# A change to a kernel

A Trainium2 kernel in raw Bass. Each change is traced through the code before it is run; then its result is given, and at the end why.

## The inputs

The reference program's inputs, by name, type and shape:

~~~text
x: float32 [6250, 128]
src: int32 [106250]
dst: int32 [106250]
edge_attr_20: float32 [106250, 20]
edge_weight: float32 [106250]
L0_gnn_W: float32 [128, 128]
L0_gnn_b: float32 [128]
L0_gnn_gamma: float32 [128]
L0_gnn_beta: float32 [128]
L1_gnn_W_in2f: float32 [128, 128]
L1_gnn_W_f1: float32 [128, 20]
L1_gnn_b_f1: float32 [128]
L1_gnn_W_f2: float32 [128, 128]
L1_gnn_b_f2: float32 [128]
L1_gnn_W_o1: float32 [128, 128]
L1_gnn_b_o1: float32 [128]
L1_gnn_W_o2: float32 [128, 128]
L1_gnn_b_o2: float32 [128]
L2_gnn_theta_w: float32 [4, 128, 128]
L2_gnn_theta_b: float32 [4, 128]
L2_gnn_phi_w: float32 [4, 128, 128]
L2_gnn_phi_b: float32 [4, 128]
L3_gnn_W1: float32 [128, 128]
L3_gnn_b1: float32 [128]
L3_gnn_W2: float32 [128, 128]
L3_gnn_b2: float32 [128]
~~~

## The kernel

This version passes the check below. Parts that the changes do not touch are left out, as marked.

~~~python
import concourse.bass as bass
from concourse import mybir
from contextlib import ExitStack
P = 128
N = 6250
E = 106250
F = 128
K_ATTR = 20
NT = -(-N // P)
N_PAD = NT * P
GROUP = 7
SIZES = [6] * 7 + [5, 2]
STARTS = [sum(SIZES[:g]) for g in range(len(SIZES))]
NG = len(SIZES)
GN = GROUP * P
UNROLL = 32
HALF = 16
T = -(-E // (P * UNROLL)) * UNROLL
ITERS = T // UNROLL
E_PAD = P * T
FULL = E // T
REST = E - FULL * T
SLOTS = 32
BUFS = 4
SPAN = BUFS * HALF
ROUNDS = T // SPAN
QUAD = 4
CQ = HALF // QUAD
ACCS = 4
TB = -(-T // P)
BLOCK = 32
BLOCKS = T // BLOCK
BIG = 1.0e38
EPS = 1e-5
ALPHA = 0.01
SMU_S = 2.0 ** 0.5 * 2.5 * (1 - ALPHA)
SMU_G = (1 - ALPHA) / SMU_S
ROW_SUM = E_PAD
ROW_MAX = E_PAD + 1
LAYERS = 4
KA = QUAD * K_ATTR + 1
NW = 5 + 2 * LAYERS
COLS = 32
OWN = 28
BATCH = (COLS - OWN) * P
LAST = T // COLS - 1
LATE = HALF + QUAD
CHUNKS = 7
PART = NT // CHUNKS
SPREAD = 32
LOW = 4
SOLO = HALF - 1
# ... lines 53 to 59 stand in the diff
def pieces(n, per):
    return [(t, min(per, n - t)) for t in range(0, n, per)]
def gnn_kernel(nc, x, src, dst, edge_attr, edge_weight, w0, b0, gamma, beta, w_in2f, w_f1, b_f1,
               w_f2, b_f2, w_o1, b_o1, w_o2, b_o2, theta_w, theta_b, phi_w, phi_b, w1, b1, w2, b2, out):
    f32, i32, u32, bf16 = mybir.dt.float32, mybir.dt.int32, mybir.dt.uint32, mybir.dt.bfloat16
    i16 = mybir.dt.int16
    ALU = mybir.AluOpType
    ACT = mybir.ActivationFunctionType
    ds = bass.ds
    ctx = ExitStack()
    with ctx:
        def sb(name, shape, dt=f32):
            return ctx.enter_context(nc.sbuf_tensor(name, shape, dt))
        def dram(name, shape, dt=f32):
            return nc.dram_tensor(name, shape, dt, kind="Internal").ap()
        cleared = []
        def sem(name, phase=True):
            s = ctx.enter_context(nc.semaphore(name))
            if phase:
                cleared.append(s)
            return s
        def wait(eng, s, value):
            if not isinstance(value, int) or value > 0:
                eng.wait_ge(s, value)
        def hold(eng, s, value):
            if not isinstance(value, int) or value > 0:
                eng.wait_ge(s, value)
                if not isinstance(value, int):
                    eng.sem_inc(held[eng.engine], 1)
        table = dram("table", (N_PAD, F))
        run_rows = dram("run_rows", (E_PAD + 2, F))
        fill_rows = dram("fill_rows", (E_PAD + N_PAD, F))
        attr_pad = dram("attr_pad", (E_PAD, K_ATTR))
        src_rows = dram("src_rows", (2, T * P), bf16)
        src_keys = dram("src_keys", (T * P,), i16)
        x_rows = dram("x_rows", (N_PAD, F))
        solo_rows = dram("solo_rows", (T // COLS, P), i32)
        carry_rows = [dram(f"carry_rows{k}", (N_PAD + P, F)) for k in range(2)]
        dst_blocks = dram("dst_blocks", (P * BLOCKS + 1, BLOCK))
        acc_dram = [dram(f"acc{k}", (N_PAD + P, F)) for k in range(ACCS)]
        run_view = run_rows[0:E_PAD, :].rearrange("(p t) f -> p (t f)", t=T)
        fill_view = fill_rows[0:E_PAD, :].rearrange("(p t) f -> p (t f)", t=T)
        XF = sb("XF", [P, NT * F])
        TF = sb("TF", [P, NT * F])
        X = XF[:, :].rearrange("p (t f) -> p t f", t=NT)
        TBL = TF[:, :].rearrange("p (t f) -> p t f", t=NT)
        BASE = sb("BASE", [P, NT, F])
        HT = BASE[:, :, :].rearrange("p a b -> p (a b)")
        blank = HT[:, 0:HALF * F]
        KEEP = sb("KEEP", [P, T])
        RESET = sb("RESET", [P, T])
# ... lines 111 to 122 left out
        zeros = Z[:, 0:HALF * F]
        neutral = sb("neutral", [2, F])
        no_node = sb("no_node", [1, BLOCK])
        WORK = sb("WORK", [P, 4 * HALF * F])
        RUN = WORK[:, :].rearrange("p (b t f) -> p b t f", b=BUFS, t=HALF)
        CARRY = WORK[:, 4 * HALF * F - NT * F:].rearrange("p (t f) -> p t f", f=F)
        FILL = WORK[:, 2 * HALF * F:].rearrange("p (h t f) -> p h t f", h=2, t=HALF)
# ... lines 130 to 155 left out
        stage = sb("stage", [P, BUFS, HALF], i32)
        G = Z[:, HALF * F:HALF * F + 8 * F].rearrange("p (a f) -> p a f", f=F)
# ... lines 158 to 168 left out
        WT = sb("WT", [P, 2, F])
# ... lines 170 to 174 left out
        WE = sb("WE", [P, LAYERS, 2 * F])
# ... lines 176 to 193 left out
        TOT = sb("TOT", [P, 2, QUAD * F])
        S = sb("S", [P, 2 * HALF * P // 2])
        SROW = S[0:2, :].bitcast(bf16).rearrange("p (h n) -> p h n", h=2)
        SOLO_I = rowb[0:1, 0:2, :].bitcast(i32)
        PIECES = [v.bitcast(bf16).rearrange("p (t f) -> p t f", t=NT)
                  for v in (XF[:, 0:NT * F // 2], XF[:, NT * F // 2:NT * F], Z[:, :])]
        OHOT = TF[:, 0:2 * PART * BATCH // 2].bitcast(bf16).rearrange("p (s k e) -> p s k e", s=2, k=PART)
        KEYS = S[:, 0:NT * SPREAD // 2]
        KEYS_I = S[:, 0:NT * SPREAD // 2].bitcast(i16).rearrange("p (t e) -> p t e", t=NT)
        EKEYS_I = AF[:, 0:BATCH].bitcast(i16).rearrange("p (h e) -> p h e", h=2)
        EKEYS = AF[:, 0:BATCH].bitcast(bf16).rearrange("p (h e) -> p h e", h=2)
        banks = [ctx.enter_context(nc.psum_tensor(f"bank{i}", [P, 1024], f32)) for i in range(4)]
        def gsl(g, first=0, n=None):
            a = STARTS[g] + first
            return slice(a, a + (SIZES[g] if n is None else n))
        def group_rows(ap, g):
            return ap[0:N_PAD, :].rearrange("(p t) f -> p t f", t=NT)[:, gsl(g), :]
        def bank(i, n=1):
            return banks[i // 2][:, i % 2 * 512:(i % 2 + n) * 512]
        KW = PART * SPREAD // 2
        assert LOW * KW <= 512 and (CHUNKS - LOW) * KW <= 512
# ... lines 215 to 225 left out
        staged, reduced = sem("staged"), sem("reduced")
        stored = [sem(f"stored{i}") for i in range(BUFS)]
# ... lines 228 to 237 left out
        held = {e.engine: sem(f"held_{n}") for n, e in (("sp", nc.sync), ("pool", nc.gpsimd), ("act", nc.scalar))}
# ... lines 239 to 246 left out
        keys_in = [sem(f"keys_in{i}") for i in range(2)]
        onehot, oh_used = sem("onehot"), sem("oh_used")
        solo_in = sem("solo_in")
        solo_sp, solo_act = sem("solo_sp"), sem("solo_act")
        e_copied, e_turned = sem("e_copied"), sem("e_turned")
        x_saved = sem("x_saved")
        x_back, tbl_back, carry_in = ([sem(f"{n}{g}") for g in range(NG)] for n in ("x_back", "tbl_back", "carry_in"))
        landed = [sem(f"landed{i}", phase=False) for i in range(SLOTS)]
# ... lines 255 to 260 left out
        assert cleared[-1].num - cleared[0].num + 1 == len(cleared)
        class Total:
            gathers = [0] * SLOTS
            rows = [0, 0]
            patches = 0
        total = Total()
        def clear():
            with nc.Block() as block:
                @block.sync
                def _(sp):
                    sp.sem_clear(range(cleared[0].num, cleared[-1].num + 1))
        class Steps:
            def __init__(self, eng, s):
                self.eng, self.s, self.n = eng, s, 0
# ... lines 275 to 277 left out
            def join(self):
                wait(self.eng, self.s, self.n)
# ... lines 280 to 282 left out
        with nc.Block() as block:
            @block.gpsimd
            def _(pool):
# ... lines 286 to 292 left out
                st.did(pool.iota(iota_pi[:], [[1, 1]], base=0, channel_multiplier=1))
                st.did(pool.iota(iota_i[:], [[1, P]], base=0, channel_multiplier=0))
                st.join()
                pool.affine_select(out=ident[:], in_=ones[:], compare_op=ALU.is_equal, fill=0.0,
                                   base=0, pattern=[[-1, P]], channel_multiplier=1)
                pool.affine_select(out=lower[:], in_=ones[:], compare_op=ALU.is_ge, fill=0.0,
                                   base=0, pattern=[[-1, P]], channel_multiplier=1)
                pool.affine_select(out=upper[:], in_=ones[:], compare_op=ALU.is_ge, fill=0.0,
                                   base=0, pattern=[[1, P]], channel_multiplier=-1)
            @block.vector
            def _(dve):
# ... lines 304 to 306 left out
                dve.memset(no_node[:], float(2 * N_PAD))
# ... lines 308 to 313 left out
            def _(sp):
# ... lines 315 to 330 left out
            def _(act):
# ... lines 332 to 351 left out
        with nc.Block() as block:
            @block.tensor
            def _(pe):
# ... lines 355 to 360 left out
                for l in range(LAYERS):
                    for k, first in ((4 + l, True), (4 + LAYERS + l, False)):
                        m = nc.tensor.matmul(bank(5)[:, l * F:(l + 1) * F], ones[0:1, :], rowb[:, k, :],
                                             start=first, stop=not first)
                m.then_inc(pe_done, 1)
            @block.scalar
            def _(act):
                for k in range(NW):
                    act.wait_ge(pe_done, k + 1)
                    p = bank(k % 4)[:, 0:F]
                    if k < 2:
                        last = act.copy(WT[:, k, :], p)
                    elif k in (2, 4):
                        g, lin = (WF2G, WF2L) if k == 2 else (WO2G, WO2L)
                        act.activation(g[:], p, ACT.Copy, scale=SMU_G)
                        last = act.activation(lin[:], p, ACT.Copy, scale=ALPHA)
                    elif k == 3:
                        last = act.copy(WO1[:], p)
                    else:
                        which, l = divmod(k - 5, LAYERS)
                        last = act.copy(WE[:, l, 0:F] if which == 0 else BASE[:, l, :], p)
                    last.then_inc(cp_done, 1)
                act.wait_ge(pe_done, NW + 1)
                act.copy(bias_o2[:], bank(4)[:, 0:F])
                act.copy(bias_g[:, :, :].rearrange("p a b -> p (a b)"), bank(4)[:, F:3 * F])
                act.copy(bias_e[:, :, :].rearrange("p a b -> p (a b)"), bank(5))
                act.activation(cols[:, 5:6], cols[:, 4:5], ACT.Copy, scale=SMU_S)
            @block.gpsimd
            def _(pool):
# ... lines 390 to 393 left out
                pool.affine_select(out=G[:, 0, :], in_=ones[:], compare_op=ALU.is_equal, fill=0.0,
                                   base=1, pattern=[[-1, P]], channel_multiplier=1)
                pool.affine_select(out=G[:, 1, :], in_=ones[:], compare_op=ALU.is_ge, fill=0.0,
                                   base=1 - P, pattern=[[-1, P]], channel_multiplier=1)
            @block.sync
            def _(sp):
# ... lines 400 to 406 left out
            def _(dve):
# ... lines 408 to 438 left out
                st.did(dve.tensor_single_scalar(seg[:, 0:1], iota_p[:], float(N_PAD), ALU.add))
                st.did(dve.tensor_single_scalar(SCAT[:], SRCF[:], float(ONE), ALU.add))
                st.did(dve.tensor_copy(cont_cols[:, 0, :], seg[:, 2:3].to_broadcast([P, P])))
                st.did(dve.tensor_copy(cont_cols[:, 1, :], seg[:, 1:2].to_broadcast([P, P])))
# ... lines 443 to 456 left out
        assert first_free + TB * P <= 4 * (T + 8)
        srct = SRC_T[:, 0:2 * TB * P].rearrange("t (k b p) -> t k b p", k=2, b=TB)
        KEY_T = WORK[:, 9 * (T + 8):9 * (T + 8) + TB * P // 2].bitcast(i16)
        assert 9 * (T + 8) + TB * P // 2 <= 4 * HALF * F
# ... lines 461 to 499 left out
        def copy_turned(act, g, b):
            act.wait_ge(turned, g + 1)
            wait(act, projected, g - 1)
            for t, n in pieces(SIZES[g], 4):
                i = act.copy(FT[:, g % 2, t * P:(t + n) * P], bank(b + t // 4)[:, 0:n * P])
            i.then_inc(turned_sb, 1)
        def store_table(sp):
            for g in range(NG):
                sp.wait_ge(table_ready, g + 1)
                sp.dma_start(group_rows(table, g), TBL[:, gsl(g), :]).then_inc(table_out, 16)
# ... lines 510 to 512 left out
        with nc.Block() as block:
            @block.vector
            def _(dve):
                st = Steps(dve, order_v)
                le, tile, upto, last, first, has, root, node = (tmpn[:, k, :] for k in range(8))
                dve.tensor_tensor(ohl, iota_bf[:, :].unsqueeze(1).to_broadcast([P, BLOCKS, P]),
                                  LOB[:, BLOCK - 1:T:BLOCK].unsqueeze(2).to_broadcast([P, BLOCKS, P]),
                                  ALU.is_equal).then_inc(hot, 1)
                dve.tensor_tensor(ohh, iota_bf[:, 0:NT].unsqueeze(1).to_broadcast([P, BLOCKS, NT]),
                                  HIB[:, BLOCK - 1:T:BLOCK].unsqueeze(2).to_broadcast([P, BLOCKS, NT]),
# ... lines 523 to 568 left out
                st.then(dve.tensor_copy(first, bank(7)[:, 0:NT]))
                dve.tensor_tensor(deg[:], last_pad[:, 1:NT + 1], first, ALU.subtract).then_inc(cp_done, 1)
# ... lines 571 to 577 left out
                for g in range(NG):
                    dve.wait_ge(ht_turned, g + 1)
                    for t, n in pieces(SIZES[g], 4):
                        i = dve.tensor_tensor(TBL[:, gsl(g, t, n), :],
                                              bank(2 + 2 * (g % 2) + t // 4)[:, 0:n * P]
                                              .rearrange("p (t f) -> p t f", f=F),
                                              dinv[:, gsl(g, t, n)].unsqueeze(2).to_broadcast([P, n, F]), ALU.mult)
                    i.then_inc(table_ready, 1)
                st.then(dve.tensor_single_scalar(last, last_pad[:, 1:NT + 1], -1.0, ALU.add))
                dve.wait_ge(src_turned, 3 * TB)
                st.then(dve.tensor_single_scalar(seg[:, 3:4], iota_p[:], float(N_PAD), ALU.add))
                st.did(dve.tensor_scalar(SCAT[:], SRCF[:], seg[:, 3:4], None, ALU.subtract))
                for o, row in ((idx_sum, ROW_SUM), (idx_max, ROW_MAX)):
                    st.then(dve.tensor_single_scalar(le, last, -float(row), ALU.add))
                    st.then(dve.tensor_tensor(le, le, has, ALU.mult))
                    st.then(dve.tensor_single_scalar(le, le, float(row), ALU.add))
                    st.then(dve.tensor_copy(o[:], le))
                st.then(dve.tensor_single_scalar(node, node, float(E_PAD), ALU.add))
                st.then(dve.tensor_tensor(le, first, node, ALU.subtract))
# ... lines 597 to 604 left out
            def _(pe):
# ... lines 606 to 634 left out
                nc.tensor.transpose(bank(1)[0:T // COLS, 0:P], SRCF[:, SOLO:T:COLS], ident[:]).then_inc(src_turned, 1)
# ... lines 636 to 656 left out
            def _(act):
# ... lines 658 to 663 left out
                for g in range(NG):
# ... lines 665 to 670 left out
                    for k in range(3 * TB):
# ... lines 672 to 674 left out
                        act.copy(srct[0:w, which, b, :] if which < 2 else keyt[0:w, b, :], bank(1)[0:w, 0:P]).then_inc(src_sb, 1)
                    act.wait_ge(src_turned, 3 * TB + 1)
                    act.copy(carried[0:T // COLS, :].bitcast(i32), bank(1)[0:T // COLS, 0:P]).then_inc(src_sb, 1)
# ... lines 678 to 688 left out
                act.copy(W1Q[:, :, :].rearrange("k q f -> k (q f)"), bank(0)[0:KA, :])
                act.copy(W21Q[:, :, :].rearrange("k q f -> k (q f)"), bank(1)[0:KA, :])
            @block.gpsimd
            def _(pool):
                pool.iota(KEYS_I, [[1, NT], [0, SPREAD]], base=ONE, channel_multiplier=NT)
                pool.wait_ge(blocks_ready, 1)
                pool.wait_ge(blocks_out, 32)
                for k, tiles in enumerate(splits):
# ... lines 697 to 700 left out
                    total.rows[k] += 16 * len(tiles)
            @block.sync
            def _(sp):
# ... lines 704 to 722 left out
                for k in range(ACCS):
                    rows = acc_dram[k].rearrange("(p t) f -> p (t f)", p=P)
                    for a, w in pieces((NT + 1) * F, HALF * F):
                        store(rows[:, a:a + w], zeros[:, 0:w])
                rows = carry_rows[0].rearrange("(p t) f -> p (t f)", p=P)
                for a, w in pieces((NT + 1) * F, HALF * F):
                    store(rows[:, a:a + w], zeros[:, 0:w])
                sp.wait_ge(src_sb, 3 * TB + 1)
                store(solo_rows[:, :], carried[0:T // COLS, :].bitcast(i32))
                rows = src_keys.rearrange("(t p) -> t p", p=P)
# ... lines 733 to 750 left out
        def whole_rows(dve, st, g, base, index, back):
            s = g % 2
            if "table" in back:
# ... lines 754 to 756 left out
            dve.wait_ge(rows_landed[s], base[s] + 16 * sum(SIZES[s:g + 1:2]))
# ... lines 758 to 760 left out
        def update(block, index, base, post, norm_x, weights, finish, before, scatter=False, save=False, back=()):
# ... lines 762 to 773 left out
            def _(pool):
# ... lines 775 to 788 left out
            def _(dve):
                st = Steps(dve, order_v)
                before["dve"](dve, st)
                def front(g):
                    s = g % 2
                    whole_rows(dve, st, g, base, index, back)
# ... lines 795 to 800 left out
                        node_scale(dve, st, g)
                for g in range(NG + lag):
                    if g < NG:
                        front(g)
                    if g >= lag and on_v is not None:
                        dve.wait_ge(projected, g - lag + 1)
                        on_v(dve, g - lag)
            @block.scalar
            def _(act):
                before["act"](act)
                def rows(g):
                    if on_a is not None:
                        act.wait_ge(projected, g + 1)
                        on_a(act, g)
                if norm_x:
                    for g in range(NG + 2):
                        if 1 <= g <= NG:
                            copy_turned(act, g - 1, 0)
                        if g < NG:
                            node_norm(act, g)
                        if g >= 2:
                            rows(g - 2)
                else:
                    for g in range(NG):
                        copy_turned(act, g, 0)
                        rows(g)
            @block.tensor
            def _(pe):
                before["pe"](pe)
                for g in range(NG):
                    pe.wait_ge(feat_ready if norm_x else rows_used, g + 1)
                    wait(pe, turned_sb, g)
                    turn_features(pe, g, 0).then_inc(turned, 1)
                    pe.wait_ge(turned_sb, g + 1)
                    wait(pe, table_ready, g - 1 if len(weights) == 1 else g)
                    if on_v is not None and on_a is not None:
                        wait(pe, based, g)
                    for k, weight in enumerate(weights):
                        for t in range(SIZES[g]):
                            first = 2 + 2 * (k if len(weights) > 1 else g % 2)
                            m = nc.tensor.matmul(bank(first + t // 4)[:, t % 4 * F:(t % 4 + 1) * F],
                                                 FT[:, g % 2, t * P:(t + 1) * P], weight,
                                                 start=True, stop=True)
                    m.then_inc(projected, 1)
            @block.sync
            def _(sp):
                before["sp"](sp)
                if save:
                    for g in range(NG):
                        save_x(sp, g, rows_used)
                store_table(sp)
# ... lines 852 to 880 stand in the diff
                def body(it, first=False):
                    for j in range(SPAN):
                        b, k = j // HALF, j % HALF
                        if k == 0:
                            c = it * BUFS + b
# ... lines 886 to 892 stand in the diff
                            .then_inc(landed[j % SLOTS], 16)
                for it in range(ROUNDS):
                    body(it, first=it == 0)
                for b in range(BUFS):
                    pool.wait_ge(stored[b], stored_all[b])
            def carry_out(pool):
                pool.wait_ge(cp_done, 2)
                pool.indirect_dma_start(carry_dram, table_row(carry_dram, idx_carry[:]), carried[:], None)\
                    .then_inc(patched, 16)
            def carry_clear(pool):
                for g in range(NG):
                    pool.wait_ge(carry_in[g], 16)
                pool.indirect_dma_start(carry_dram, table_row(carry_dram, idx_carry[:]), unset[:], None)\
                    .then_inc(patched, 16)
                wait(pool, patched, pbase + 32)
            def act_part(act):
# ... lines 909 to 937 stand in the diff
                    if g < NG:
                        wait(act, split_low, g - 2)
                        for t, n, ps in rest_banks(g):
                            act.copy(ps, TBL[:, gsl(g, t, n), :])
                        act.copy(PIECES[0][:, gsl(g), :], TBL[:, gsl(g), :]).then_inc(split, 1)
                    if g > 0:
                        act.wait_ge(rest, g)
# ... lines 945 to 953 stand in the diff
                if fill:
                    dve.memset(blank, 0.0).then_inc(blanked, 1)
                st.did(dve.tensor_copy(bank(6)[:, 0:LOW * KW], KEYS[:, 0:LOW * KW]))
                st.did(dve.tensor_copy(bank(7)[:, 0:(CHUNKS - LOW) * KW], KEYS[:, LOW * KW:CHUNKS * KW]))
                st.join()
                for g in range(NG + 1):
                    if g < NG:
                        dve.wait_ge(split, g + 1)
                        for t, n, ps in rest_banks(g):
                            i = dve.tensor_tensor(ps, ps, PIECES[0][:, gsl(g, t, n), :], ALU.subtract)
                        i.then_inc(rest, 1)
                    if g > 0:
                        dve.wait_ge(split_mid, g)
                        dve.wait_ge(rest, g)
                        for t, n, ps in rest_banks(g - 1):
# ... lines 969 to 982 stand in the diff
                def body(it, first=False, last=False):
                    for j in range(SPAN):
                        b, k = j // HALF, j % HALF
                        h, slot = j // COLS, j % COLS
# ... lines 987 to 1011 stand in the diff
                dve.wait_ge(pe_done, 1)
                st.then(dve.tensor_tensor(carry_t[:, 0, 1:P], bank(0)[:, 0:P - 1],
                                          (CONT_R if maximum else CONT)[:, 1:P],
                                          ALU.add if maximum else ALU.mult))
                dve.tensor_tensor_scan(carry_t[:, 1, :], (CHAIN_R if maximum else CHAIN)[:],
                                       carry_t[:, 0, :], neutral_value, op0, op1).then_inc(cp_done, 1)
                dve.wait_ge(pe_done, 2)
                dve.tensor_copy(carried[:], bank(1)[:, 0:P]).then_inc(cp_done, 1)
# ... lines 1020 to 1035 stand in the diff
                                                     OHOT[:, ((h + 1) * CHUNKS + c) % 2, k, :],
                                                     start=c + k + n == 0,
# ... lines 1038 to 1052 stand in the diff
                nc.tensor.transpose(bank(1)[:, 0:P], carry_t[:, 1, :], ident[:]).then_inc(pe_done, 1)
                pe.wait_ge(cp_done, 2)
            def sp_part(sp):
                def store(c, b, first, n):
# ... lines 1057 to 1076 stand in the diff
                    if "x" in back:
                        sp.dma_start(X[:, gsl(g), :], group_rows(x_rows, g)).then_inc(x_back[g], 16)
# ... lines 1079 to 1086 stand in the diff
                                .then_inc(zeroed[b % 2], 16)
                        if last and b == BUFS - 1:
                            for first, n in tail:
# ... lines 1090 to 1104 stand in the diff
                    sp.dma_start(CARRY[:, gsl(g), :], group_rows(carry_dram, g)).then_inc(carry_in[g], 16)
                    if g > 0:
                        restore(g)
                for b in range(BUFS):
                    sp.wait_ge(stored[b], stored_all[b])
                    if fill:
                        sp.wait_ge(zeroed[b % 2], 16 * ITERS)
            return {"pool": pool_part, "act": act_part, "dve": dve_part, "pe": pe_part, "sp": sp_part,
                    "carry_out": carry_out, "carry_clear": carry_clear}
        def layer(maximum, index, post, norm_x, weights, finish, scatter=False, back=(), save=False):
            before = passing(maximum, total.patches, scatter, back)
            base = list(total.rows)
            with nc.Block() as block:
                update(block, index, base, post, norm_x, weights, finish, before, scatter, save, back)
            clear()
            for k in range(SLOTS):
                total.gathers[k] += 16 * turns(k)
            total.patches += 32
            for s in range(2):
                total.rows[s] += 16 * sum(SIZES[s::2])
        def post_gcn(bias):
            def post(dve, st, g, s):
                rows = NR[:, s, 0:SIZES[g], :]
                st.then(dve.tensor_tensor(rows, rows, TBL[:, gsl(g), :], ALU.add))
                st.then(dve.tensor_tensor(rows, rows, per_node(g), ALU.mult))
                if bias is None:
                    return dve.scalar_tensor_tensor(X[:, gsl(g), :], rows, 0.0, X[:, gsl(g), :],
                                                    ALU.max, ALU.add)
                return dve.tensor_tensor(FE[:, s, 0:SIZES[g], :], rows,
                                         bias_g[:, bias, :].unsqueeze(1).to_broadcast([P, SIZES[g], F]), ALU.add)
            return post
        def per_node(g):
            return dinv[:, gsl(g)].unsqueeze(2).to_broadcast([P, SIZES[g], F])
        def products(g, b=None):
            b = 2 + 2 * (g % 2) if b is None else b
            for t, n in pieces(SIZES[g], 4):
                yield t, n, bank(b + t // 4)[:, 0:n * F].rearrange("p (t f) -> p t f", f=F)
        def plain_rows(act, g):
            for t, n, ps in products(g):
                i = act.copy(TBL[:, gsl(g, t, n), :], ps)
            i.then_inc(table_ready, 1)
        def gcn_rows(dve, g):
            for t, n, ps in products(g):
                i = dve.tensor_tensor(TBL[:, gsl(g, t, n), :], ps,
                                      dinv[:, gsl(g, t, n)].unsqueeze(2).to_broadcast([P, n, F]), ALU.mult)
            i.then_inc(table_ready, 1)
        def edgeconv_rows(bias, theta_bank=2, phi_bank=4):
            def on_v(dve, g):
                for t, n, ps in products(g, phi_bank):
                    i = dve.tensor_tensor(BASE[:, gsl(g, t, n), :], ps,
                                          bias.unsqueeze(1).to_broadcast([P, n, F]), ALU.add)
                i.then_inc(based, 1)
            def on_a(act, g):
                for t, n, ps in products(g, theta_bank):
                    i = act.copy(TBL[:, gsl(g, t, n), :], ps)
                i.then_inc(table_ready, 1)
            return on_v, on_a
        layer(False, idx_sum, post_gcn(None), True, [WT[:, 1, :]], (None, plain_rows), scatter=True,
              back=("table", "x"))
        QI = UNROLL // QUAD
        attr_view = attr_pad.rearrange("(p t) k -> p (t k)", t=T)
        with nc.Block() as block:
            @block.gpsimd
            def _(pool):
                pool.indirect_dma_start(HX[:, 2 * QUAD - 1, :], None, table,
                                        bass.IndirectOffsetOnAxis(first_dst[:].bitcast(u32), 0))\
                    .then_inc(patched, 16)
                def body(it):
                    for j in range(UNROLL):
                        h, a = j // HALF, j % ACCS
                        n = it * (16 * UNROLL // ACCS) + 16 * (j // ACCS)
                        hold(pool, added[a], n)
                        if j % QUAD == 0:
                            hold(pool, totalled, it * QI + j // QUAD + 1)
                        pool.indirect_dma_start(
                            acc_dram[a],
                            bass.IndirectOffsetOnAxis(stage[:, h, j % HALF:j % HALF + 1].bitcast(u32), 0),
                            TOT[:, j // QUAD % 2, a * F:(a + 1) * F], None, compute_op=ALU.add).then_inc(added[a], 16)
                body(0)
                with pool.Fori(1, ITERS) as it:
# ... lines 1185 to 1188 left out
            def _(sp):
                def fill(c, h, part, used):
                    n = HALF // 2
                    hold(sp, expanded, used)
                    sp.dma_start(FILL[:, h, part * n:(part + 1) * n, :].rearrange("p t f -> p (t f)"),
                                 fill_view[:, ds((c * HALF + part * n) * F, n * F)]).then_inc(fill_in[h], 16)
                def body(it):
                    for h in range(2):
                        c = it * 2 + h
                        fill(c, h, 0, (c - 2) * HALF + HALF // 2)
                        hold(sp, attr_turned, (c - 1) * CQ)
                        sp.dma_start(AT[:, h, :, 0:KA - 1],
                                     attr_view[:, ds(c * HALF * K_ATTR, HALF * K_ATTR)]
                                     .rearrange("p (q k) -> p q k", q=CQ)).then_inc(attr_in[h], 16)
                        hold(sp, spread, (c - 1) * CQ)
                        sp.dma_start(SROW[:, h, :], src_rows[:, ds(c * HALF * P, HALF * P)])\
                            .then_inc(rows_in[h], 16)
                        fill(c, h, 1, (c - 1) * HALF)
                body(0)
                with sp.Fori(1, ITERS) as it:
                    body(it)
            @block.tensor
            def _(pe):
# ... lines 1212 to 1253 left out
                def body(it, first=False, last=False):
                    for q in range(QI):
                        if not last or q + 2 < QI:
                            turn(it, q + 2)
                            spread_src(it, q + 2)
                        if not last or q + 1 < QI:
                            hide(it, q + 1)
                        filters(it, q)
                        if not first or q > 0:
# ... lines 1263 to 1271 left out
                body(0, first=True)
                with pe.Fori(1, ITERS - 1) as it:
                    body(it)
                body(ITERS - 1, last=True)
                sum_same(ITERS - 1, QI - 1)
            @block.scalar
            def _(act):
                def copy_attr(it, q):
# ... lines 1280 to 1282 left out
                    act.copy(ATT[:, q % 4, :], bank(0)[0:KA, 0:P]).then_inc(attr_sb, 1)
# ... lines 1284 to 1289 left out
                def copy_totals(it, q):
# ... lines 1291 to 1295 left out
                    act.copy(TOT[:, q % 2, :], bank(1)).then_inc(totalled, 1)
# ... lines 1297 to 1302 left out
                def body(it, first=False, last=False):
                    for q in range(QI):
                        if not last or q + 2 < QI:
                            copy_attr(it, q + 2)
                        if not last or q + 1 < QI:
                            gelu(it, q + 1)
                        if not first or q > 0:
# ... lines 1310 to 1317 left out
                body(0, first=True)
                with act.Fori(1, ITERS - 1) as it:
                    body(it)
                body(ITERS - 1, last=True)
                copy_totals(ITERS - 1, QI - 1)
            @block.vector
            def _(dve):
                dve.wait_ge(patched, total.patches + 16)
                def expand(it, q):
                    n = it * QI + q
                    h = q // CQ % 2
                    for j in range(QUAD):
# ... lines 1330 to 1334 left out
                        dve.scalar_tensor_tensor(HX[:, s, :], HX[:, s - 1 if s else 2 * QUAD - 1, :],
                                                 KEEP[:, ds(t, 1)], FILL[:, h, k, :], ALU.mult, ALU.add)\
# ... lines 1337 to 1340 left out
                        dve.scalar_tensor_tensor(SAME[:, q % 4, j, :],
                                                 bank(6 + q % 2)[:, j * P:(j + 1) * P], SRCF[:, ds(t, 1)],
                                                 lower[:], ALU.is_equal, ALU.mult,
                                                 accum_out=rank[:, q % 4, j:j + 1]).then_inc(compared, 1)
                def pick_firsts(it, q):
# ... lines 1346 to 1348 left out
                    dve.scalar_tensor_tensor(pick[:, q % 4, :], rank[:, q % 4, :], 1.0,
                                             SCAT[:, ds(n * QUAD, QUAD)], ALU.is_equal, ALU.mult)\
                        .then_inc(picked, 1)
                def message(it, q):
# ... lines 1353 to 1356 left out
                    for j in range(QUAD):
                        dve.scalar_tensor_tensor(MSG[:, q % 2, j, :],
                                                 bank(4 + q % 2)[:, j * F:(j + 1) * F],
                                                 WEIGHT[:, ds(n * QUAD + j, 1)], HX[:, q % 2 * QUAD + j, :],
                                                 ALU.mult, ALU.mult).then_inc(messaged, 1)
                def body(it, last=False):
                    for q in range(QI):
                        if not last or q + 1 < QI:
                            expand(it, q + 1)
                        message(it, q)
                        if not last or q + 1 < QI:
# ... lines 1368 to 1371 left out
                with dve.Fori(1, ITERS - 1) as it:
                    body(it)
                body(ITERS - 1, last=True)
        clear()
        total.patches += 16
# ... lines 1377 to 1386 left out
        linear_part = TOT[:, :, :].rearrange("p a (b f) -> p (a b) f", f=F)
        on_v, on_a = edgeconv_rows(bias_e[:, 0, :], 6, 0)
        with nc.Block() as block:
            @block.gpsimd
            def _(pool):
                pool.iota(KEYS_I, [[1, NT], [0, SPREAD]], base=ONE, channel_multiplier=NT)
            @block.sync
            def _(sp):
                def table_rows(g):
                    save_x(sp, g, var_ready)
                    sp.wait_ge(table_ready, g + 1)
                    sp.dma_start(group_rows(table, g), TBL[:, gsl(g), :]).then_inc(table_out, 16)
# ... lines 1399 to 1411 left out
            def _(dve):
# ... lines 1413 to 1421 left out
                for g in range(NG + 2):
                    if g + 1 < NG:
                        sums(g + 1)
                    if 1 <= g <= NG:
# ... lines 1426 to 1433 left out
                        st.then(dve.tensor_tensor(X[:, gsl(a), :], X[:, gsl(a), :], bias_o2[:, :].unsqueeze(1)
                                                  .to_broadcast([P, SIZES[a], F]), ALU.add))
# ... lines 1436 to 1442 left out
            def _(pe):
                for g in range(NG + 2):
# ... lines 1445 to 1461 left out
                    if g >= 2:
# ... lines 1463 to 1465 left out
                        for k, first in enumerate((6, 0)):
                            for t in range(SIZES[b]):
                                m = nc.tensor.matmul(bank(first + t // 4)[:, t % 4 * F:(t % 4 + 1) * F],
# ... lines 1469 to 1480 left out
            def _(act):
                for g in range(NG + 2):
                    s = g % 2
                    if g < NG:
                        act.wait_ge(agg_turned, g + 1)
                        for t, n in pieces(SIZES[g], 4):
                            i = act.copy(NR[:, s, t:t + n, :].rearrange("p t f -> p (t f)"),
# ... lines 1488 to 1508 left out
        layer(False, idx_sum, post_gcn(0), False, [W12[:, 1, :]], (gcn_rows, None), back=("table",))
        last = passing(False, total.patches, back=("table", "x"))
        base = list(total.rows)
        with nc.Block() as block:
            @block.gpsimd
            def _(pool):
                last["pool"](pool)
                for g in range(NG):
                    run_ends(pool, idx_sum, g)
                    if g == 0:
                        last["carry_out"](pool)
            @block.vector
            def _(dve):
                st = Steps(dve, order_v)
                last["dve"](dve, st)
                for g in range(NG):
                    s = g % 2
                    rows = NR[:, s, 0:SIZES[g], :]
                    whole_rows(dve, st, g, base, idx_sum, ("table", "x"))
                    st.then(dve.tensor_tensor(rows, rows, TBL[:, gsl(g), :], ALU.add))
                    st.then(dve.tensor_tensor(rows, rows, per_node(g), ALU.mult))
                    st.then(dve.tensor_tensor(rows, rows, bias_g[:, 1, :].unsqueeze(1)
                                              .to_broadcast([P, SIZES[g], F]), ALU.add))
                    dve.tensor_tensor(X[:, gsl(g), :], X[:, gsl(g), :], rows, ALU.add).then_inc(rows_used, 1)
            @block.scalar
            def _(act):
                last["act"](act)
            @block.tensor
            def _(pe):
                last["pe"](pe)
            @block.sync
            def _(sp):
                last["sp"](sp)
# ... lines 1542 to 1565 left out
~~~

## The check

Each version is built for the chip and then run in the instruction-level simulator with its race detector on. The run must end, and the outputs must be finite and agree with the reference within bounds. A version can fail by a data race, a semaphore race, a deadlock, NaN or inf, wrong values, a read of memory that it has not written, or a refusal by the build. The simulator fills memory that was never written with NaN and refuses most reads of bytes that still belong to an earlier tile.

## Change 1, to the kernel above

~~~diff
--- before.py
+++ after.py
@@ -53,7 +53,7 @@
 SHARE = P // 2
 REGS = 16
 ONE = 0x3F80
-assert T % SPAN == 0 and SPAN == 2 * SLOTS
+assert T % SPAN == 0 and SPAN == 2 * SLOTS and ROUNDS % 2 == 1
 assert SPAN == 2 * COLS and COLS == SLOTS and PART * CHUNKS == NT and QUAD * CHUNKS <= OWN < COLS
 assert ONE + N_PAD < 0x7F00 and BATCH % SPREAD == 0
 assert sum(SIZES) == NT and max(SIZES) <= GROUP and T % BLOCK == 0 and E < E_PAD
@@ -852,29 +852,22 @@
                 sp.wait_ge(table_out, 16 * NG)
                 if save:
                     sp.wait_ge(x_saved, 16 * NG)
+        def own(batch):
+            return LATE if batch == ROUNDS - 1 else OWN
+        def taken(it, h, slot):
+            return it > 0 and h == 1 and own(it) <= slot < own(it) + COLS - OWN
+        def landings(it, h, slot):
+            return sum(not taken(i, k, slot) for i in range(it + 1) for k in range(2) if (i, k) <= (it, h))
         def turns(k):
-            if k == SOLO:
-                return T // COLS - (ROUNDS - 1)
-            return T // COLS - (LATE <= k < LATE + COLS - OWN) if k < OWN else 2
+            return sum(not taken(it, h, k) for it in range(ROUNDS) for h in range(2))
         def passing(maximum, pbase, fill=False, back=()):
             base = list(total.gathers)
-            def alone(eng, regs, first, n, s):
-                for a in range(first, first + n, REGS):
-                    eng.reg_load(regs, SOLO_I[0:1, 0, a:a + REGS])
-                    for k in range(REGS):
-                        row = eng.snap(regs[k], min_val=0, max_val=N_PAD - 1)
-                        eng.dma_start(RUN[a + k:a + k + 1, 0, SOLO, :], table[ds(row, 1), :]).then_inc(s, 16)
             scale = RESET if maximum else KEEP
             op0, op1 = (ALU.add, ALU.max) if maximum else (ALU.mult, ALU.add)
             neutral_value = -BIG if maximum else 0.0
             carry_dram = carry_rows[1 if maximum else 0]
             tail = ((0, 8), (8, 6), (14, 2))
             stored_all = [16 * ROUNDS] * (BUFS - 1) + [16 * (ROUNDS - 1 + len(tail))]
-            def own(m):
-                return LATE if m == LAST else OWN
-            def taken(it, h, slot):
-                m = it * 2 + h
-                return m > 0 and own(m) <= slot < own(m) + COLS - OWN
             def rest_banks(g):
                 return products(g, 2 * (g % 3))
             def pool_part(pool):
@@ -886,7 +879,7 @@
                             wait(pool, staged, c + 1)
                             wait(pool, stored[b], it * 16)
                             wait(pool, reduced, (c - 1) * HALF)
-                        if taken(it, j // COLS, j % COLS) or j == SOLO and not first:
+                        if taken(it, j // COLS, j % COLS):
                             continue
                         pool.indirect_dma_start(RUN[:, b, k, :], None, table,
                                                 table_row(table, stage[:, b, k:k + 1]))\
@@ -909,29 +902,18 @@
                 def indices(c, b):
                     wait(act, reduced, (c - BUFS + 1) * HALF)
                     act.copy(stage[:, b, :], SRCF[:, c * HALF:(c + 1) * HALF]).then_inc(staged, 1)
-                def rows_out(m, h):
-                    act.wait_ge(oh_used, m * CHUNKS)
-                    wait(act, e_turned, m - 1)
-                    act.copy(TOT[:, h, 0:BATCH], bank(2 + h)[:, 0:BATCH]).then_inc(e_copied, 1)
-                regs = [act.alloc_register(f"row_act{total.patches}_{k}") for k in range(REGS)]
-                def solo(it, h):
-                    if h == 0:
-                        hold(act, solo_in, it * 16 + 16)
-                        hold(act, stored[0], it * 16 + 16)
-                        hold(act, reduced, it * SPAN + HALF + 1)
-                        alone(act, regs, SHARE, REGS, solo_act)
-                    else:
-                        alone(act, regs, SHARE + REGS, P - SHARE - REGS, solo_act)
-                def mixed(it, first=False, last=False):
-                    for h in range(1 if first else 0, 2):
+                def rows_out(batch):
+                    act.wait_ge(oh_used, batch * CHUNKS)
+                    wait(act, e_turned, batch - 1)
+                    act.copy(TOT[:, batch % 2, 0:BATCH], bank(2 + batch % 2)[:, 0:BATCH]).then_inc(e_copied, 1)
+                def mixed(it, last=False):
+                    for h in range(2):
                         c = it * BUFS + 2 * h + 2
-                        more = not (last and h == 1)
-                        rows_out(it * 2 + h, h)
-                        if more:
+                        if h == 1 and it > 0:
+                            rows_out(it)
+                        if not (last and h == 1):
                             indices(c, (2 * h + 2) % BUFS)
                             indices(c + 1, (2 * h + 3) % BUFS)
-                        if not last:
-                            solo(it, h)
                 for b in range(BUFS):
                     indices(b, b)
                 for g in range(NG + 1):
@@ -945,9 +927,8 @@
                         for t, n, ps in rest_banks(g - 1):
                             i = act.copy(PIECES[1][:, gsl(g - 1, t, n), :], ps)
                         i.then_inc(split_mid, 1)
-                solo(0, 0)
                 for it in range(ROUNDS):
-                    mixed(it, first=it == 0, last=it == ROUNDS - 1)
+                    mixed(it, last=it == ROUNDS - 1)
             def dve_part(dve, st):
                 dve.memset(unset[:], neutral_value)
                 st.then(dve.memset(RUN[:, BUFS - 1, HALF - 1, :], neutral_value))
@@ -969,14 +950,14 @@
                             i = dve.tensor_tensor(PIECES[2][:, gsl(g - 1, t, n), :], ps,
                                                   PIECES[1][:, gsl(g - 1, t, n), :], ALU.subtract)
                         i.then_inc(split_low, 1)
-                def one_hot(it, h, c):
-                    n = (it * 2 + h) * CHUNKS + c
+                def one_hot(batch, c):
+                    n = (batch - 1) * CHUNKS + c
                     if c == 0:
-                        dve.wait_ge(keys_in[1 - h], it * 16 + 16)
+                        dve.wait_ge(keys_in[batch % 2], 16 * ((batch + 1) // 2))
                     wait(dve, oh_used, n - 1)
                     shape = [P, PART, BATCH // SPREAD, SPREAD]
-                    dve.tensor_tensor(OHOT[:, (h * CHUNKS + c) % 2, :, :].rearrange("p k (a e) -> p k a e", e=SPREAD),
-                                      EKEYS[:, 1 - h, :].rearrange("p (a e) -> p a e", e=SPREAD).unsqueeze(1)
+                    dve.tensor_tensor(OHOT[:, n % 2, :, :].rearrange("p k (a e) -> p k a e", e=SPREAD),
+                                      EKEYS[:, batch % 2, :].rearrange("p (a e) -> p a e", e=SPREAD).unsqueeze(1)
                                       .to_broadcast(shape),
                                       keys(c).unsqueeze(2).to_broadcast(shape),
                                       ALU.is_equal).then_inc(onehot, 1)
@@ -987,25 +968,18 @@
                         t = it * SPAN + j
                         row = RUN[:, b, k, :]
                         if taken(it, h, slot):
-                            q = slot - own(it * 2 + h)
+                            q = slot - own(it)
                             if q == 0:
-                                dve.wait_ge(e_turned, it * 2 + h)
-                            row = bank(4 + h)[:, q * P:(q + 1) * P]
-                        elif j == SOLO and not first:
-                            dve.wait_ge(solo_sp, it * (16 * SHARE))
-                            dve.wait_ge(solo_act, it * (16 * (P - SHARE)))
-                        elif slot == SOLO:
-                            dve.wait_ge(landed[slot], base[slot] + it * 16 + (16 if h == 0 else 32))
-                        elif slot >= OWN:
-                            dve.wait_ge(landed[slot], base[slot] + (32 if last else 16))
+                                dve.wait_ge(e_turned, it)
+                            row = bank(4 + it % 2)[:, q * P:(q + 1) * P]
                         else:
-                            dve.wait_ge(landed[slot], base[slot] + it * 32 + 16 * (h + 1))
+                            dve.wait_ge(landed[slot], base[slot] + 16 * landings(it, h, slot))
                         wait(dve, reduced, t)
                         bp, kp = (b, k - 1) if k else ((b - 1) % BUFS, HALF - 1)
                         dve.scalar_tensor_tensor(RUN[:, b, k, :], RUN[:, bp, kp, :], scale[:, t:t + 1],
                                                  row, op0, op1).then_inc(reduced, 1)
-                        if slot < QUAD * CHUNKS and slot % QUAD == QUAD - 1 and not (last and h == 1):
-                            one_hot(it, h, slot // QUAD)
+                        if j % (2 * QUAD) == 2 * QUAD - 1 and j < 2 * QUAD * CHUNKS and not last:
+                            one_hot(it + 1, j // (2 * QUAD))
                 for it in range(ROUNDS):
                     body(it, first=it == 0, last=it == ROUNDS - 1)
                 st.then(dve.memset(carry_t[:, 0, :], neutral_value))
@@ -1020,16 +994,16 @@
                 if fill:
                     st.then(dve.memset(AF[:], 1.0))
             def pe_part(pe):
-                def turn_rows(m, h):
-                    pe.wait_ge(e_copied, m)
-                    pe.wait_ge(reduced, (m - 1) * COLS + 1)
+                def turn_rows(batch, h):
+                    pe.wait_ge(e_copied, batch)
+                    pe.wait_ge(reduced, (batch - 1) * SPAN + 1)
                     for q in range(COLS - OWN):
                         i = nc.tensor.transpose(bank(4 + h)[:, q * P:(q + 1) * P], TOT[:, h, q * P:(q + 1) * P],
                                                 ident[:])
                     i.then_inc(e_turned, 1)
-                def gather_rows(m, h, first=False):
+                def gather_rows(batch, h, first=False):
                     for c in range(CHUNKS):
-                        pe.wait_ge(onehot, (m - 1) * CHUNKS + c + 1)
+                        pe.wait_ge(onehot, (batch - 1) * CHUNKS + c + 1)
                         for k in range(PART):
                             for n in range(3):
                                 i = nc.tensor.matmul(bank(2 + h)[:, 0:BATCH], PIECES[n][:, c * PART + k, :],
@@ -1038,15 +1012,15 @@
                                                      stop=c == CHUNKS - 1 and k == PART - 1 and n == 2)
                         i.then_inc(oh_used, 1)
                         if c == 0 and not first:
-                            turn_rows(m - 1, 1 - h)
+                            turn_rows(batch - 1, 1 - h)
                 pe.wait_ge(split_mid, NG)
                 pe.wait_ge(split_low, NG)
                 gather_rows(1, 1, first=True)
-                pe.addr_align(256, max_nops=8)
-                with pe.Fori(1, ROUNDS) as it:
+                with pe.Fori(1, (ROUNDS - 1) // 2) as pair:
                     for h in range(2):
-                        gather_rows(it * 2 + h, h)
-                turn_rows(LAST, LAST % 2)
+                        gather_rows(pair * 2 + h, h)
+                gather_rows(ROUNDS - 1, 0)
+                turn_rows(ROUNDS - 1, 0)
                 pe.wait_ge(reduced, T)
                 nc.tensor.transpose(bank(0)[:, 0:P], RUN[:, BUFS - 1, HALF - 1, :], ident[:]).then_inc(pe_done, 1)
                 pe.wait_ge(cp_done, 1)
@@ -1057,20 +1031,12 @@
                     wait(sp, reduced, c * HALF + first + n)
                     sp.dma_start(run_view[:, ds((c * HALF + first) * F, n * F)],
                                  RUN[:, b, first:first + n, :].rearrange("p t f -> p (t f)")).then_inc(stored[b], 16)
-                def load_keys(m, h):
-                    wait(sp, onehot, (m - 2) * CHUNKS)
-                    sp.dma_start(EKEYS_I[:, h, :], src_keys[ds((m * COLS + own(m)) * P, BATCH)]
-                                 .rearrange("(a n) -> a n", a=1).to_broadcast([P, BATCH])).then_inc(keys_in[h], 16)
-                    if h == 0:
-                        sp.dma_start(SOLO_I[:, 0, :], solo_rows[ds(m, 1), :]).then_inc(solo_in, 16)
-                regs = [sp.alloc_register(f"row_sp{total.patches}_{k}") for k in range(REGS)]
-                def solo(it, b):
-                    if b == 1:
-                        wait(sp, solo_in, it * 16 + 16)
-                        wait(sp, stored[0], it * 16 + 16)
-                        wait(sp, reduced, it * SPAN + HALF + 1)
-                    if b > 0:
-                        alone(sp, regs, (b - 1) * REGS, REGS if b < BUFS - 1 else SHARE - 2 * REGS, solo_sp)
+                def load_keys(batch):
+                    wait(sp, onehot, (batch - 2) * CHUNKS)
+                    first = batch * SPAN + COLS + own(batch)
+                    sp.dma_start(EKEYS_I[:, batch % 2, :], src_keys[first * P:first * P + BATCH]
+                                 .rearrange("(a n) -> a n", a=1).to_broadcast([P, BATCH]))\
+                        .then_inc(keys_in[batch % 2], 16)
                 def restore(g):
                     if "table" in back:
                         sp.dma_start(TBL[:, gsl(g), :], group_rows(table, g)).then_inc(tbl_back[g], 16)
@@ -1079,8 +1045,8 @@
                 def body(it, last=False):
                     for b in range(BUFS):
                         c = it * BUFS + b
-                        if b % 2 == 1 and not last:
-                            load_keys(it * 2 + b // 2 + 2, b // 2)
+                        if b == 1 and it + 2 < ROUNDS:
+                            load_keys(it + 2)
                         if fill:
                             wait(sp, reduced, c * HALF + HALF // 2)
                             sp.dma_start(fill_view[:, ds(c * HALF * F, HALF * F)], blank)\
@@ -1090,15 +1056,13 @@
                                 store(c, b, first, n)
                         else:
                             store(c, b, 0, HALF)
-                        if not last:
-                            solo(it, b)
-                load_keys(1, 1)
+                load_keys(1)
                 if fill:
                     sp.wait_ge(blanked, 1)
                 for it in range(ROUNDS):
                     body(it, last=it == ROUNDS - 1)
                 if back:
-                    sp.wait_ge(oh_used, LAST * CHUNKS)
+                    sp.wait_ge(oh_used, (ROUNDS - 1) * CHUNKS)
                     restore(0)
                 wait(sp, patched, pbase + 16)
                 for g in range(NG):
~~~

### Trace

1. The hunks, in order:
   - The assert gains `ROUNDS % 2 == 1`.
   - `own` and `taken` move out of `passing`, and with `turns` they count by round. `landings` is new. `alone` goes.
   - The pool no longer skips slot SOLO.
   - ACT loses `solo`. `rows_out(batch)` copies bank 2/3 to TOT once per round.
   - DVE: `one_hot(batch, c)` touches OHOT, EKEYS, keys_in and oh_used. Its row source is bank(4 + it % 2), and the landed waits are new.
   - PE: `turn_rows` and `gather_rows` count by batch, the loop becomes Fori over pairs plus a peeled batch, and `addr_align` goes.
   - SP: `load_keys(batch)` once per round, `solo` goes, and the oh_used wait before `restore` changes.

2. Constants. T = 26*32 = 832, ROUNDS = 13, CHUNKS = 7, SPAN = 64, BATCH = 512. 13 is odd, so the assert holds. Batches run 1..12. `own` is 28, except 20 for batch 12. Taken columns are j = 60..63 in rounds 1..11 and j = 52..55 in round 12.

3. Do the landed counts agree with the gathers?
   - Slot 15 is never taken. `landings(0,0,15)` = 1, `(6,1,15)` = 14, `(12,1,15)` = 26 = `turns(15)`.
   - Slot 28: round 0 gives 1 and 2. Round 1 h=0 gives 3, and h=1 is taken. Round 12 h=0 gives 14 and h=1 gives 26-11 = 15 = `turns(28)`.
   - Slot 20: round 12 h=0 gives 25, h=1 is taken, and turns is 25.
   - The pool skips on the same `taken`. `total.gathers` grows by `16 * turns(k)`, so later bases match.

4. Can two gathers share one landed semaphore in flight? The Trainium skill's DMA page warns that a second DMA's partial increments can fill the first's count. Slot k is issued at j = k and k+32. Chunk c waits `reduced` at (c-1)*16, so chunk c-2, which uses the same slots, has been consumed. At it=1, b=2 (c=6) the wait is 80, which covers j 0..15 of round 1. Only one gather is in flight.

5. SOLO's row RUN[:,0,15] is now gathered in every round. For it=1, b=0 the pool waits stored[0] >= 16 and reduced >= 48. The old row was stored, and its reader j=16 finished by reduced 17. The index `stage[:, 0, 15:16]` is written by `indices`, which copies all 16 columns, and staged >= c+1 is awaited. Its overwrite waits reduced (c-3)*16, which comes after the consumption of that chunk.

6. Keys.
   - `load_keys(1)` reads column 64+32+28 = 124, and round 1 takes j=60, t = 124. Batch 12 starts at 768+32+20 = 820, ends at 824, and lies within 832.
   - Loads are batch 1 first, then it+2 for it 0..10, which gives 2..12.
   - DVE waits: batch 1 is keys_in[1] at 16, batch 2 keys_in[0] at 16, batch 3 keys_in[1] at 32, and batch 12 keys_in[0] at 96, its sixth load.
   - The overwrite of EKEYS half b%2 waits onehot >= (b-2)*7. Batch 3 waits 7, so batch 1's reads are done and its keys wait has passed. Neither a memory race nor a shared count arises.

7. One-hots. `j % 8 == 7 and j < 56` gives j = 7,15,...,55, c = 0..6, in rounds 0..11. n runs 0..83. PE reads parity ((h+1)*7 + c) % 2: batch 1 gives c%2 and n = c; batch 2 gives (7+c)%2 and n = 7+c; batch 3 gives c%2 and n = 14+c. The slots match. The rewrite at n waits oh_used >= n-1, so index n-2 has been read.

8. PE trips. The old `Fori(1, ROUNDS)` reached batch 25 = LAST, so the end is exclusive. `Fori(1, 6)` covers pairs 1..5, batches 2..11. Batch 1 stands before and batch 12 after, with h = 0 = 12%2. Turns are 1..11 inside gathers 2..12, then 12, so e_turned ends at 12 and oh_used at 84. `restore` waits 12*7 = 84, which is every read of PIECES and OHOT.

9. Does the slower turn make a cycle?
   - In round b, DVE at j=31 (c=3) waits oh_used >= 7b+2. PE must pass chunk 0 of batch b+1 (one-hot from j=7), then `turn_rows(b)`, then chunk 1 (one-hot from j=15).
   - `turn_rows(b)` needs e_copied >= b and reduced >= 64(b-1)+1. ACT's `rows_out(b)` needs oh_used >= 7b and e_turned >= b-1, with earlier `indices` waits of at most reduced 64b.
   - All of that precedes j=31. The e_turned wait at j=60 is therefore reachable.
   - Round 0: ACT skips rows_out. PE starts gather 2 only in round 1, where DVE's j=7 one-hot comes from keys loaded in body(0).
   - Round 12: no one-hot is made and batch 12 was finished from round 11's. ACT copies 12 after oh_used 84, PE turns 12, and DVE reads at j=52. ACT's last `reduced` wait before that copy is 768, already met.

10. PSUM reuse.
    - Gather b+2 writes bank 2+b%2 after PE's own wait e_copied >= b in `turn_rows(b)`. Meanwhile ACT may copy batch b while PE fills the other bank.
    - Turn b writes bank 4+b%2. Its last DVE readers were in round b-2, and reduced >= 64(b-1)+1 passes all of them. Round b-1's reads are in the other bank.
    - Could DVE be missed when the turn is delayed? It waits e_turned >= b at q=0, which for round 12 is 12.
    - TOT half b%2 is rewritten after e_turned >= b-1, past turn b-2.
    - Banks 2..5 served `rest_banks` earlier, and PE waits both split counters at NG first.

11. Removed blocks. The waits in `alone` and `solo` guarded only their own writes and the solo_in load. solo_rows is still written and never read in the printed lines. The solo semaphores keep their place in the contiguous range. `addr_align` orders nothing. Stores keep their count: stored_all is 16*13, or 16*15 for the last buffer.

12. Names and types. `own`, `taken` and `landings` take Python integers in unrolled loops. Only PE sees a register expression, and only in waits. The matmul, copy and transpose operands keep their shapes: [P,512] fp32 is one bank. The left-out lines that might reuse one of these names are not decisive.

13. Forecast. The riskiest new access is the turn of batch b into bank(4 + b % 2) beside DVE's reads. It is closed by `pe.wait_ge(reduced, (batch - 1) * SPAN + 1)` and, on the reader's side, by `dve.wait_ge(e_turned, it)`. The counts, parities and loop ends agree in the first, middle and last trips, so a pass is expected.

Verdict before the run: it passes the check (chance of passing: 90 in 100).

### Result

The version failed with a data race.

~~~text
RaceCondition: Single-core race (core 0)
READ(stage) without proper synchronization with prior op WRITE(stage) which is Activation instruction #215, but this READ is only synchronized with Activation instructions through #214.
Prior Instruction I-7284 : ACT TensorCopy out=[dt.int32@stage_set+32:[[64, 128], [1, 16]]] in=[dt.float32@SRCF_set+32:[[832, 128], [1, 16]]]  update:S[staged]++1
Current Instruction I-1493 :  PL DMACopy out=[dt.float32@WORK_set+4096:[[8192, 128], [1, 128]]] in=[dt.float32@table_set:[[128, 6272], [1, 128]], dt.uint32@stage_set+32:[[64, 128], [1, 1]], R[Pool_last_index_1491]] queue=qPoolDynamic mode=Copy oob_is_err=True cce_op=AluOpType.bypass single_packet=False ant_dge_precooked=False  update:S[landed0]+=16
~~~

## Trying a fix

In the message, the write `stage_set+32` from `SRCF_set+32` is `indices(2, 2)`; the read is the pool's gather into `WORK_set+4096`, `RUN[:, 2, 0, :]`, with chunk 2's first index. ACT stages chunks 0 to 3 before the splits. The old `mixed(0)` began at h = 1 through `first=it == 0`; the new one runs h = 0 too, where c = 0*4 + 2*0 + 2 = 2, so it stages chunks 2 and 3 again. Their `reduced` waits are for -16 and 0, so none is emitted. The pool's `staged` >= 3 is met by the first copies, and `reduced` >= 16 orders it at most after the splits, likely instruction #214. The second copy, #215, is unordered with the gather. It also puts `staged` two ahead for every later chunk. Round 0 must skip h = 0; a further wait would leave that miscount.

~~~diff
--- before.py
+++ after.py
@@ -908,5 +908,5 @@
                     act.copy(TOT[:, batch % 2, 0:BATCH], bank(2 + batch % 2)[:, 0:BATCH]).then_inc(e_copied, 1)
                 def mixed(it, last=False):
-                    for h in range(2):
+                    for h in range(1 if it == 0 else 0, 2):
                         c = it * BUFS + 2 * h + 2
                         if h == 1 and it > 0:
~~~

ACT then stages 0 to 3, 4 and 5 in round 0, four chunks in each of rounds 1 to 11, and 50 and 51 in round 12: 6 + 44 + 2 = 52 = T / HALF, each once. So `staged` >= c + 1 again names chunk c's copy. `rows_out(it)` still runs for rounds 1 to 12. The patch adds no wait. What remains is a second fault in the new key, one-hot or turn counts, though recounting them finds none. Chance of passing: 90 in 100.

The patched version passed the check.

The run confirms that starting round 0 at h = 1 clears the reported race and that the rest of the change passes with it; the patched version was not run on a chip. The patch cures the fault: chunks 2 and 3 are staged once each, and `staged` counts chunks again. It adds no wait and gives up no part of the change. Leaving chunks 2 and 3 out of the prologue would be another place to mend.

## Why change 1 failed

The deciding rule is that a repeated write needs its own ordering with the read, even where it stores the same values. It comes from the message; the Trainium skill's overview also calls unsynced concurrent access a real hazard. Before the change, `range(1 if first else 0, 2)` kept round 0 away from the chunks that the prologue had staged. The extra increments are the graver part: `indices(4, 0)` becomes increment 7, while chunk 4 waits for 5, so a chip could gather with old indices.

The trace in hindsight. Step 5 went wrong. It says that `stage[:, 0, 15:16]` "is written by `indices`, which copies all 16 columns, and staged >= c+1 is awaited". It assumed that increment c+1 belongs to chunk c and never counted the `indices` calls. Its line "Its overwrite waits reduced (c-3)*16" also fails for the repeated c = 2 and 3, where no wait exists.

Step 1 recorded only the loss of `solo` and the new `rows_out` from the ACT hunk and passed over the changed loop head. Step 9 noted that "Round 0: ACT skips rows_out" without asking what else the h = 0 trip does there. Step 13's claim that the counts "agree in the first, middle and last trips" is false for `staged`.

The printed lines show it: listing ACT's chunks gives 0, 1, 2, 3, 2, 3, 4, 5 where the old code gave 0, 1, 2, 3, 4, 5. The landed, keys, one-hot and PE counts recount correctly, and the patched version, which leaves them as they were, passed.

To carry over. When a producer loop's first-trip special case is removed, list its calls through the prologue and first trip against the consumer's wait values. A guard that skips non-positive values can leave a repeated early write unordered.
